# A change to a kernel

A Trainium2 kernel in raw Bass. Each change is traced through the code before it is run; then its result is given, and at the end why.

## The inputs

The reference program's inputs, by name, type and shape:

~~~text
L0_attn_x: float32 [8, 512, 128]
L0_attn_Wg: float32 [128, 128]
L0_attn_bg: float32 [128]
L0_attn_Wi: float32 [128, 128]
L0_attn_bi: float32 [128]
L0_attn_A: float32 [128]
L0_attn_Bp: float32 [128]
L0_attn_Cp: float32 [128]
L0_attn_Dp: float32 [128]
L0_attn_gamma: float32 [128]
L0_attn_beta: float32 [128]
L0_attn_Wfg: float32 [128, 128]
L0_attn_bfg: float32 [128]
L0_attn_Wfu: float32 [128, 128]
L0_attn_bfu: float32 [128]
L0_attn_Wfd: float32 [128, 128]
L0_attn_bfd: float32 [128]
L0_attn_Wo: float32 [128, 128]
L0_attn_bo: float32 [128]
L0_ffn_Wg: float32 [128, 12]
L0_ffn_Wup: float32 [12, 128, 512]
L0_ffn_bup: float32 [12, 512]
L0_ffn_Wdown: float32 [12, 512, 128]
L0_ffn_bdown: float32 [12, 128]
~~~

## The kernel

This version passes the check below. Parts that the changes do not touch are left out, as marked.

~~~python
from contextlib import ExitStack
import concourse.bass as bass
from concourse import mybir
F32 = mybir.dt.float32
BF16 = mybir.dt.bfloat16
F16 = mybir.dt.float16
U32 = mybir.dt.uint32
I32 = mybir.dt.int32
ALU = mybir.AluOpType
ACT = mybir.ActivationFunctionType
AX = mybir.AxisListType
P = 128
D = 128
HID = 512
C = HID // P
E = 12
EX = E + 1
K = 3
T = 4096
NTT = T // P
NS = NTT // 4
NPH = 4
SEQS = ((0, 1, 2, 3), (4, 5, 6, 7), (0, 1, 2), (3, 4, 5, 6, 7))
AT = tuple(4 * s[0] for s in SEQS)
NT = tuple(4 * len(s) for s in SEQS)
FULL = K * NT[0] + E
NTL = (FULL, K * NTT + E - 1 - FULL) + tuple((K * n * P + E * (P - 1)) // P for n in NT[2:])
NG = tuple((n + 3) // 4 for n in NTL)
TILE0 = tuple(sum(NTL[:n]) for n in range(NPH))
GROUP0 = tuple(sum(NG[:n]) for n in range(NPH))
MT, ML = max(NT), max(NTL)
HS = 3
FRONT = (HS, 3, 2, 3)
GA = tuple(-((E * (P - 1) - (K * (AT[1] * (n == 1) + 4 * f) - FULL * (n == 1)) * P) // P) // 4 for n, f in enumerate(FRONT))
NA = tuple(4 * g for g in GA)
GM = -((E * (P - 1) - K * NT[0] * P) // P) // 4
NM = 4 * GM
NF, NB = 4 * HS, NT[0] - 4 * HS
CAP = MT * P + P
ROWS = E * CAP + P
# ... lines 41 to 47 stand in the diff
NROW = 7
NR = 4
ZERO = NTT * P // 2
BEYOND = 16384.0
RSQRT_SEED = float(0x5F3759DF)
R2, R1, R0 = 0.375145406, -3.335914569, 5.001549558
COUNTS = "worked out on the chip from counts of at most a list's tokens"
TILES = [(n, k) for n in range(NPH) for k in range(NTL[n])]
GROUPS = [(n, g) for n in range(NPH) for g in range(NG[n])]
NI = len(TILES)
NSC = 8
def size(n, g):
    return min(4, NTL[n] - 4 * g)
def rank(s, p):
    return NS * p + s + 1
def listed(s, p):
    n = next(n for n in (2 * p, 2 * p + 1) if s in SEQS[n])
    return n, s - SEQS[n][0]
FIRST = [("P", "WC", 0), ("PA", "TF", 0), ("PA", "TF", 1), ("P", "L", 0), ("PA", "TF", 2), ("P", "L", 1), ("P", "L", 2),
         ("PA", "B", 0), ("A", "N", 0), ("A", "N", 1), ("A", "N", 2), ("PA", "TF", 3), ("P", "KA", 0),
         ("A", "KA", 0), ("A", "RS", 0), ("A", "GL", 0), ("P", "IA", 0), ("P", "L", 3)]
SECOND = [("P", "KB", 0, 1), ("V", "R3", 0, 1), ("A", "N", 3, 2), ("V", "R4", 0, 2), ("V", "R5", 0, 2), ("V", "R6", 0, 3),
          ("V", "R7", 0, 3), ("V", "R7", 1, 3), ("V", "R7", 2, 3), ("V", "R7", 3, 3), ("V", "R8", 3, 4), ("P", "IB", 0, 6), ("V", "R9", 0, 7), ("V", "R10", 0, 7),
          ("V", "R11", 0, 12)]
THIRD = [("V", "ST", 4, 4), ("V", "ST", 5, 5), ("V", "ST", 6, 6), ("V", "ST", 7, 7), ("V", "RT", 0, 8),
         ("PA", "T", 4, 5), ("PA", "T", 5, 6), ("PA", "T", 6, 7), ("PA", "T", 7, 8),
         ("PV", "L", 4, 6), ("PV", "L", 5, 7), ("PV", "L", 6, 8), ("PV", "L", 7, 9),
         ("A", "N", 4, 9), ("A", "N", 5, 10), ("A", "N", 6, 11), ("A", "N", 7, 12),
         ("V", "Q2", 0, 9), ("P", "KC", 0, 10), ("V", "Q3", 0, 11), ("V", "Q4", 0, 12), ("V", "Q5", 0, 13), ("V", "Q6", 0, 14),
         ("V", "Q7", 0, 15)]
THIRD += [("V", "Q8", s, 16 + s // 2) for s in range(NS)]
THIRD += [("V", "R8", s, 15 + s) for s in SEQS[1]]
THIRD += [("P", "IC", 0, 23), ("V", "Q10", 0, 24), ("V", "Q11", 0, 25), ("V", "Q12", 1, 28), ("V", "A1", 1, 29), ("V", "A2", 1, 29),
          ("V", "Q13", 1, 30), ("A", "Z", 1, 30), ("V", "Z1", 1, 31), ("V", "Z2", 1, 32), ("V", "Z3", 1, 33), ("V", "Y3", 1, 35)]
BIAS = [("V", "B3", 36), ("PA", "W0", 36), ("PAV", "W1", 38), ("S", "W1", 40)]
AHEAD = 4 * NXL
def scattered_by(g):
    if g < NM - 1:
        return max(0, 2 * (g - NM + 9))
    return 18 + max(0, (g - NM - 2) // 2)
SCATTERED = tuple(scattered_by(k + AHEAD) for k in range(NTL[0] - AHEAD))
CHAIN = [
    ("V", "G0", (8, 13, 19, 27, 54, 58, 65, 72)),
    ("V", "G2", (11, 17, 24, 28, 56, 62, 68, 74)),
    ("V", "S1", (11, 18, 25, 30, 57, 62, 69, 77)),
    ("A", "G", (13, 19, 26, 32, 58, 64, 71, 78)),
    ("PA", "A1", (14, 20, 27, 33, 59, 66, 72, 79)),
    ("PA", "A2", (15, 21, 28, 34, 60, 67, 73, 80)),
    ("V", "C1", (15, 21, 29, 34, 60, 68, 73, 80)),
    ("AV", "C2", (15, 22, 29, 35, 61, 68, 74, 81)),
    ("V", "C3", (15, 24, 31, 35, 61, 68, 74, 82)),
    ("P", "A3", (18, 26, 33, 39, 63, 69, 77, 83)),
    ("V", "S3", (19, 26, 33, 39, 65, 70, 78, 83)),
    ("V", "S3'", (19, 26, 33, 39, 65, 70, 78, 83)),
    ("A", "A3", (22, 28, 36, 42, 67, 72, 79, 84)),
    ("PA", "A4", (25, 30, 37, 44, 68, 73, 80, 85)),
    ("PA", "A5", (26, 32, 38, 45, 69, 74, 81, 86)),
    ("V", "U5", (26, 32, 39, 45, 69, 76, 82, 86)),
    ("PV", "A7", (28, 34, 40, 46, 72, 78, 83, 88)),
    ("PA", "T", (29, 35, 42, 48, 73, 79, 84, 89)),
    ("V", "N", (29, 35, 42, 49, 73, 79, 84, 89)),
    ("V", "N'", (30, 36, 42, 50, 73, 80, 84, 89)),
    ("PV", "L", (30, 37, 42, 50, 74, 80, 84, 89)),
    ("A", "N", (31, 38, 44, 50, 75, 81, 85, 89)),
    ("PV", "K", (33, 38, 44, 53, 75, 81, 86, 89)),
]
POOL = (("Y", 0), ("Y", 1), ("Y", 2), ("Y", 3), ("K", 0), ("K", 1), ("K", 2), ("Y", 4), ("Y", 5), ("Y", 6), ("Y", 7),
        ("K", 3), ("K", 4), ("K", 5), ("K", 6), ("K", 7))
TABLES_A = [("V", "A0", 0), ("V", "A1", 1), ("V", "A2", 2)]
TABLES_B = [("V", "Z0", 0), ("A", "Z", 1), ("V", "Z1", 1), ("V", "Z2", 2), ("V", "Z2'", 3), ("V", "Z3", 3), ("V", "Y0", 4), ("V", "Y1", 5),
            ("V", "Y2", 6), ("V", "Y3", 7)]
TABLES_AT = {2: (TILE0[1] + 38, TILE0[1] + 44), 3: (TILE0[1] + 87, TILE0[1] + 99)}
FETCHED = tuple(min(K * NT[2], 12 + k // 2) if k > 1 else 0 for k in range(NTL[3]))
LEFT = (K * (NT[3] - 4) * P + E * (P - 1)) // P
FINAL_AT = tuple(next(k + 8 for k in range(NTL[3]) if FETCHED[k] >= K * (t + 1)) for t in range(NT[2]))
def schedule():
    slots = {x: {i: [] for i in range(-1, NI)} for x in "PAVS"}
    def put(engines, i, kind, s, p):
        for x in engines:
            slots[x][i].append((kind, s, p))
    for engines, kind, s in FIRST:
        put(engines, -1, kind, s, 0)
    for engines, kind, s, at in SECOND + THIRD:
        put(engines, at, kind, s, 0)
    for engines, kind, at in BIAS:
        put(engines, at, kind, 0, 0)
    for s in range(NS):
        for engines, kind, at in CHAIN:
            put(engines, TILE0[1] + at[s], kind, s, 1)
    for x in range(E // 2):
        put("S", 30 + x, "P", 1, x)
    for n, (a, b) in TABLES_AT.items():
        for engines, kind, at in TABLES_A:
            put(engines, a + at, kind, n, 0)
        for engines, kind, at in TABLES_B:
            put(engines, b + at, kind, n, 0)
        for x in range(E // 2):
            put("S", b + 2 + x, "P", n, x)
    for t in range(NT[2]):
        put("V", TILE0[3] + FINAL_AT[t], f"F{t % 4}", t // 4, 1)
    return slots
SLOTS = schedule()
RING = {"WC": 1, "B": 1, "T": 1, "L": 1, "K": 1, "KA": 1, "KB": 1, "IA": 1, "IB": 1, "KC": 1, "IC": 1, "A1": 1, "A2": 2, "A3": 1, "A4": 1,
        "A5": 2, "A7": 1, "W0": 1, "W1": 1}
DRAIN = {("KB", 0): "VR4", ("IB", 0): "VR9", ("KC", 0): "VQ3", ("IC", 0): "VQ10", ("T", 0): "AT", ("L", 0): "VL", ("K", 0): "VK", ("A1", 0): "AA1",
         ("A2", 0): "AA2", ("A2", 1): "VC1", ("A3", 0): "AA3", ("A4", 0): "AA4", ("A5", 0): "AA5", ("A5", 1): "VU5",
         ("A7", 0): "VA7"}
PLACE = {(x,) + step: i for x in "AV" for i in range(NI) for step in SLOTS[x][i]}
def emptied(now, step, u):
    by = DRAIN.get((step[0], u))
    return max(now, PLACE[(by[0], by[1:]) + step[1:]]) if by and now >= 0 else now
def downs(i):
    return [i - 2, i - 1, i] if i == NI - 1 else [i - 2] if i >= 2 else []
def next_group(i):
    n, k = TILES[i]
    if n == 0 and k < 8:
        return 2 if k == 7 else None
    if k == (2 if n else 3):
        return GROUP0[n] + 1
    if k and k % 4 == 0 and k // 4 + 1 < NG[n]:
        return GROUP0[n] + k // 4 + 1
    return None
def tables_next(i):
    n, k = TILES[i]
    if n == 0 and k in (2, 6):
        return k // 4 + 1
    if k == NTL[n] - 2 and n + 1 < NPH:
        return GROUP0[n + 1]
    return next_group(i) if n or k > 7 else None
def weights_next(i):
    n, k = TILES[i]
    if k == NTL[n] - 3 and n + 1 < NPH:
        return GROUP0[n + 1]
    if k in (1, 5) and (n == 0 or k == 1):
        return GROUP0[n] + k // 4 + 1
# ... lines 183 to 194 left out
def ring():
# ... lines 196 to 205 left out
    for i in range(-1, NI):
        now = i
        if i >= 0:
            for n0, j in firsts(i)[0] + firsts(i)[1]:
                take(("X", GROUP0[n0] + j // 4, j % 4), 1)
            if next_group(i) is not None:
                take(("X", next_group(i), 0), 1)
        for step in SLOTS["P"][i]:
            take(step, RING.get(step[0], 0))
    return used, last
USED, LAST = ring()
AIR = 6
def pool_dmas():
    j = {}
    for k in range(AHEAD):
        j["x", k] = len(j)
    done = 0
    for k in range(NTL[0] - AHEAD):
        j["x", k + AHEAD] = len(j)
        while done < SCATTERED[k]:
            j["s", 1, done] = len(j)
            done += 1
    while done < K * NT[1]:
        j["s", 1, done] = len(j)
        done += 1
    for kind, s in POOL:
        n, q = listed(s, 1 if kind == "K" else 0)
        for x in range(4 * K * q, 4 * K * (q + 1)):
            j["s" if kind == "K" else "y", n, x] = len(j)
    got = 0
    for x in range(NTL[3]):
        while got < FETCHED[x]:
            j["y", 2, got] = len(j)
            got += 1
        j["k", x] = len(j)
    return j
NTH = pool_dmas()
BY_PE = ((3, 0, 4), (5, 0, 4), (7, 0, 2))
class Tick:
    def __init__(self, sem):
        self.sem, self.n = sem, 0
    def on(self, i):
        i.then_inc(self.sem, 1)
        self.n += 1
        return self.n
def macaron_kernel(nc, a, out):
    with ExitStack() as ctx:
        def sb(name, shape, dt=F32):
            return ctx.enter_context(nc.sbuf_tensor(name, shape, dt))
        def sem(name):
            return ctx.enter_context(nc.semaphore(name))
        psum = [ctx.enter_context(nc.psum_tensor(f"ps{i}", [P, 512], F32)) for i in range(8)]
        HB, YB = psum[0:2], psum[2:4]
        xs = [None] + [nc.dram_tensor(f"xs{n}", [ROWS, DX[n]], F32, kind="Internal").ap() for n in range(1, NPH)]
        xna = nc.dram_tensor("xna", [1 + ZERO, D], F32, kind="Internal").ap()
# ... lines 261 to 267 stand in the diff
        BD = sb("BD", [P, E * D])
        X = sb("X", [P, NTT, D])
        XN = sb("XN", [P, NTT, DXW])
        wfdT, wfo, scrap = sb("wfdT", [P, D]), sb("wfo", [P, D]), sb("scrap", [P, D])
        wgate, wgc, avg = sb("wgate", [P, E]), sb("wgc", [P, E]), scrap
        wat = {n: sb("w_" + n, [P, D]) for n in ("Wg", "Wi", "Wfg", "Wfu", "Wfd", "Wo")}
        vec = {n: sb("v_" + n, [P, 1]) for n in
               ("bg", "bi", "A", "Bp", "Cp", "Dp", "gamma", "beta", "bfg", "bfu", "bfd")}
        bgh, bfgh, cB, cD, bc = (sb(n, [P, 1]) for n in ("bgh", "bfgh", "cB", "cD", "bc"))
        ident = sb("ident", [P, P])
        LT = sb("LT", [P, P], BF16)
        ones = sb("ones", [P, P], BF16)
        ioei, ioe = sb("ioei", [P, EX], I32), sb("ioe", [P, EX])
        capi, cap = sb("capi", [P, EX], I32), sb("cap", [P, EX])
        ioci, ioc = sb("ioci", [P, NTT], I32), sb("ioc", [P, NTT])
        iotli, iotl = sb("iotli", [P, ML], I32), sb("iotl", [P, ML])
        toki, ytki = sb("toki", [P, NTT], I32), sb("ytki", [P, NT[3]], I32)
        iopi, iop = wfo[:, :].bitcast(I32), sb("iop", [P, P], F16)
        iotpi, iotp = sb("iotpi", [P, NTL[0]], I32), sb("iotp", [P, NTL[0]], F16)
        tok = sb("tok", [P, NTT])
        st6, mv = sb("st6", [P, NTT, 6]), sb("mv", [P, NTT, 2])
        v1, nr, na, nb = (sb(n, [P, NTT]) for n in ("v1", "nr", "na", "nb"))
        V, IX, WHO = sb("V", [P, NTT, 8]), sb("IX", [P, NTT, 8], U32), sb("WHO", [P, NTT, K])
        OH16 = sb("OH16", [P, NTT, K, E], BF16)
        OHf = OH16[:, :, :, :].rearrange("p t k e -> p (t k e)")
        MF1, run1, MG1 = (sb(n, [P, E, NF], BF16) for n in ("MF1", "run1", "MG1"))
        MF2, run2, MG2 = (sb(n, [P, E, NB], BF16) for n in ("MF2", "run2", "MG2"))
        MF3, run3, MG3 = (sb(n, [P, E, NT[1]], BF16) for n in ("MF3", "run3", "MG3"))
        CT, c3, c4 = sb("CT", [P, NTT, E]), sb("c3", [P, E]), sb("c4", [P, E])
        RR0 = sb("RR0", [P, E])
        MK, SL = sb("MK", [P, NTT, E]), sb("SL", [P, NTT, E])
        M16a = MK[:, :, :].bitcast(BF16)[:, :, 0:E]
        lim, lim1, lim2, lim3, lim4, limw, step1, step2, step3, step4, mixed, c7 = (sb(n, [P, E]) for n in (
            "lim", "lim1", "lim2", "lim3", "lim4", "limw", "step1", "step2", "step3", "step4", "mixed", "c7"))
        wB, remB, endB, basB, don1, don2, donC, remC, endC, basC, endR, basR = (sb(n, [P, EX]) for n in (
            "wB", "remB", "endB", "basB", "don1", "don2", "donC", "remC", "endC", "basC", "endR", "basR"))
        donW, remW, endW, basW, don4 = (sb(n, [P, EX]) for n in ("donW", "remW", "endW", "basW", "don4"))
        nt6, remL, endL, basL, dltL, stpL, c6 = donC, remC, endC, basC, basB, step3, mixed
        tk16, PS = sb("tk16", [P, NTT, K, E]), sb("PS", [P, NTT, K])
        MK2 = tk16[:, 0:NT[0], 0, :]
        PI, PM = sb("PI", [P, NTT, K], I32), sb("PM", [P, NTT, K], I32)
        PF, TF = sb("PF", [P, NTT, K]), sb("TF", [P, NTT, K])
        SG = sb("SG", [P, NTL[0]], U32)
        EFp, eip = sb("EFp", [1, NTL[0]]), sb("eip", [1, NTL[0]])
        gl = sb("gl", [P, 1])
        one = sb("one", [P, EX])
        pad = sb("pad", [P, DXW])
        bur = wfdT[0:E * C, :]
        bor = [sb(f"bor{i}", [1, D]) for i in range(2)] + [scrap[0:1, :]]
        bob = [sb(f"bob{i}", [1, D], BF16) for i in range(3)]
        BO3 = sb("BO3", [3, D], BF16)
        sT, tg, ag = ([sb(f"{n}{c}", [P, 512]) for c in range(NR)] for n in ("sT", "tg", "ag"))
        OH = OHf[:, 0:NR * K * 4 * E].rearrange("p (q k t e) -> p q k t e", k=K, t=4, e=E)
        M = [sb(f"M{c}", [P, E, 4], BF16) for c in range(NR)]
        run4, MC = sb("run4", [P, E, 4], BF16), [sb(f"MC{c}", [P, E, 4], BF16) for c in range(NR)]
# ... lines 323 to 330 left out
        WK = sb("WK", [P, NTT, K])
# ... lines 332 to 335 left out
        gt = MK[:, :, :].rearrange("p t e -> p (t e)").rearrange("p (e t) -> p e t", t=NTT)
# ... lines 337 to 344 left out
        xl = [sb(f"xl{i}", [P, 4, DXW]) for i in range(NXL)]
        xT = [sb(f"xT{i}", [P, 512]) for i in range(2)]
        hT = [sb(f"hT{i}", [P, HID]) for i in range(3)]
        Ys = [sb(f"Ys{i}", [P, 4, D]) for i in range(NYS)]
# ... lines 349 to 360 left out
        s_iota, s_id, s_lt, s_cst, s_bp, s_ac, s_but, s_bu, s_wcp = (sem(n) for n in (
            "s_iota", "s_id", "s_lt", "s_cst", "s_bp", "s_ac", "s_but", "s_bu", "s_wcp"))
# ... lines 363 to 368 left out
        s_air = [sem(f"s_air{j}") for j in range(AIR)]
# ... lines 370 to 375 left out
        s_ys = [sem(f"s_ys{i}") for i in range(NYS)]
# ... lines 377 to 386 left out
        def drained(use):
# ... lines 388 to 392 left out
            return {"T": (s_te, r), "L": (s_m, r), "K": (s_sx, s + 2), "KA": (s_ck, 2), "KB": (s_sl0, 2),
                    "IA": (s_sg, 1), "IB": (s_sg, 2), "KC": (s_sl0, 3), "IC": (s_sg, 3), "A1": (s_e1, c), "A2": ((s_a2, c), (s_c1, 2 * c - 1))[u % 2],
                    "A3": (s_n3, c), "A4": (s_e4, c), "A5": ((s_a5, s_u5)[u % 2], c), "A7": (s_X, c), "W0": (s_wt, 1),
                    "W1": (s_wb, 2), "B": (s_bu, 1), "WC": (s_wc, 2)}[kind]
        def landing(j):
            return s_air[j % AIR], 16 * (j // AIR + 1)
        def landings(js):
            return [landing(max(j for j in js if j % AIR == r)) for r in sorted({j % AIR for j in js})]
        def through(j):
            return landings(range(max(0, j - AIR + 1), j + 1))
# ... lines 403 to 410 left out
        def turned(n, x):
            m, j = GROUP0[n] + x // 4, x % 4
# ... lines 413 to 421 left out
        def stored(m):
            n, g = GROUPS[m]
            if n < 3:
                return [(s_ys[m % NYS], 16 * sum(len(homes(*GROUPS[x])) * (2 if GROUPS[x][1] == NG[GROUPS[x][0]] - 1 else 1)
                                                 for x in range(m % NYS, m + 1, NYS)))]
# ... lines 427 to 433 left out
        def _(e):
# ... lines 435 to 453 left out
            e.wait_ge(s_cst, 1)
            for to, signal in ((xna, s_xna), (xnb, s_xnb), (xnc, s_xnc)):
                e.dma_start(to[ZERO:ZERO + 1, :], pad[0:1, 0:D]).then_inc(signal, 16)
            e.dma_start(xna[NF * P:ZERO, :].rearrange("(t p) d -> p t d", p=P),
                        pad[:, 0:D].rearrange("p (o d) -> p o d", o=1).to_broadcast([P, ZERO // P - NF, D])).then_inc(s_xna, 16)
            for n in range(1, NPH):
                e.dma_start(xs[n][E * CAP:ROWS, :], pad[:, 0:DX[n]]).then_inc(s_pad[n], 16)
# ... lines 461 to 480 left out
                    e.wait_ge(s_row, g - NXL + 1)
                for j in range(size(n, g)):
                    e.dma_start(xl[m % NXL][:, j, 0:DX[n]], xs[n][bass.ds(at[j], P), :]
                                ).then_inc(s_xl[m % NXL] if g else s_x1[j], 16)
            def pads(n, x):
                if x % 2 == 0:
                    e.wait_ge(s_ep, n)
                    _, at = nc.values_load_multi_w_load_instructions(
                        eP[n][0:1, 2 * x:2 * x + 4], engines=(e.engine,), min_val=0, max_val=E * CAP - P,
                        skip_runtime_bounds_check_because=COUNTS)
                    for j in range(4):
                        pad_at[j] = at[j]
                for j in (0, 1):
                    e.dma_start(xs[n][bass.ds(pad_at[2 * (x % 2) + j], P), :], pad[:, 0:DX[n]]).then_inc(s_pad[n], 16)
            def bias3():
                for n in range(3):
                    e.wait_ge(s_bp, 2 * n + 1)
                    e.dma_start(BO3[n:n + 1, :], bob[n][:]).then_inc(s_b3, 16)
            def store_y(m):
                n, g = GROUPS[m]
                e.wait_ge(s_Y, TILE0[n] + 4 * g + size(n, g))
                for to, at in homes(n, g):
                    e.dma_start(ys[to].rearrange("(j p) d -> p j d", p=P)[:, 4 * at:4 * at + size(n, g), :],
                                Ys[m % NYS][:, 0:size(n, g), :]).then_inc(s_ys[m % NYS], 16)
            def store(g, a=0, b=4):
                e.dma_start(ov[:, 4 * g + a:4 * g + b, :], X[:, 4 * g + a:4 * g + b, :]).then_inc(s_out, 16)
            load_down(4, E)
            for q in SEQS[1]:
                load_x(q)
            for n in vec:
                e.dma_start(vec[n][:], a["attn_" + n].rearrange("(p o) -> p o", o=1)).then_inc(s_v, 16)
            for n in wat:
                e.dma_start(wat[n][:], a["attn_" + n]).then_inc(s_v, 16)
            for i, (n, k) in enumerate(TILES):
                if i == 4:
                    e.wait_ge(s_xn, 4)
                    spread_rows(xnb, 0, 4, s_xnb)
                    spread_rows(xnc, 0, 4, s_xnc)
                if i == 14:
                    e.wait_ge(s_xn, NS)
                    spread_rows(xnc, 4, 8, s_xnc)
                for step in SLOTS["S"][i]:
                    if step[0] == "W1":
                        bias3()
                    else:
                        pads(*step[1:])
                for q in range(2):
                    if n == 3 and k == FINAL_AT[4 * q + 3] + 4:
                        e.wait_ge(s_fin, q + 1)
                        store(q)
                m = GROUP0[n] + k // 4
                if n and k % 4 == 0 and k // 4 + 2 < NG[n]:
                    load_rows(m + 2)
                if n < 3 and k % 4 == 2 and k >= 4:
                    store_y(m - 1)
# ... lines 536 to 542 stand in the diff
            e.wait_ge(s_cb[3], 2)
            for w in through(NTH["k", LEFT - 1]):
                e.wait_ge(*w)
            for q in range(4):
                load_y(q)
            e.wait_ge(s_dn, NI)
            for m in range(len(GROUPS) - NYS, len(GROUPS)):
                for w in stored(m):
                    e.wait_ge(*w)
            load_y(4)
            e.wait_ge(s_fe, 1)
            store(3)
            e.wait_ge(s_fin, 4)
            store(4)
            e.wait_ge(s_fe, 2)
            store(5)
            e.wait_ge(s_fin, 5)
            store(6)
            e.wait_ge(s_fe, 3)
            store(7, 0, 2)
            e.wait_ge(s_fin, 6)
            store(7, 2, 4)
            e.wait_ge(s_out, 16 * (NS + 1))
        @block.gpsimd
        def _(e):
            po = Tick(s_pool)
            po.on(e.memset(ident[:], 0.0))
            e.wait_ge(s_pool, po.n)
            e.affine_select(out=ident[:], in_=ident[:], compare_op=ALU.not_equal, fill=1.0, base=0, pattern=[[-1, P]],
                            channel_multiplier=1).then_inc(s_id, 1)
            e.iota(ioei[:], [[1, EX]], base=0, channel_multiplier=0)
            e.iota(capi[:], [[CAP, EX]], base=0, channel_multiplier=0)
            e.iota(ioci[:], [[P, NTT]], base=0, channel_multiplier=0)
            e.iota(iotli[:], [[1, ML]], base=0, channel_multiplier=0)
            e.iota(iotpi[:], [[P, NTL[0]]], base=0, channel_multiplier=0)
            e.iota(iopi[:], [[1, P]], base=0, channel_multiplier=0)
            e.iota(ytki[:], [[K, NT[3]]], base=0, channel_multiplier=K * NT[3])
            e.iota(toki[:], [[P, NTT]], base=-ZERO, channel_multiplier=1).then_inc(s_iota, 1)
            po.on(e.memset(LT[:], 1.0))
            e.wait_ge(s_pool, po.n)
            po.on(e.affine_select(out=LT[:], in_=LT[:], compare_op=ALU.is_gt, fill=0.0, base=0, pattern=[[1, P]],
# ... lines 584 to 591 stand in the diff
                    e.wait_ge(s_xnb, 32)
                    e.wait_ge(s_sg, 2)
                if k == NM:
                    e.wait_ge(s_xnc, 48)
                    e.wait_ge(s_sg, 3)
                if m >= NXL:
                    e.wait_ge(s_xp, m - NXL + 1)
                j = NTH["x", k]
                if j >= AIR:
                    e.wait_ge(*landing(j - AIR))
                e.indirect_dma_start(
                    xl[m % NXL][:, k % 4, 0:D], None, xna if k < NA[0] else xnb if k < NM else xnc, bass.IndirectOffsetOnAxis(SG[:, k:k + 1], 0),
                    oob_is_err=False).then_inc(s_air[j % AIR], 16)
            def scatter_x(s, p, x):
                n, q = listed(s, p)
                t, k = 4 * q + x // K, x % K
                if x == 0:
                    e.wait_ge(s_xn, rank(s, p))
                    e.wait_ge(s_sx, s + 2 if p else 1)
                j = NTH["s", n, 4 * K * q + x]
                e.wait_ge(*landing(j - AIR))
                e.indirect_dma_start(
                    xs[n], bass.IndirectOffsetOnAxis(SX[n][:, k, t:t + 1], 0), XN[:, AT[n] + t, 0:DX[n]], None,
                    oob_is_err=False).then_inc(s_air[j % AIR], 16)
            def gather_y(n, t, k):
                s = SEQS[n][t // 4]
                if t == 0 and k == 0:
                    e.wait_ge(s_sy, n + 1)
                    for m in range(GROUP0[n + 1] - NYS, GROUP0[n + 1]):
                        for w in stored(m):
                            e.wait_ge(*w)
                before = 2 if n == 2 else s // 4
                if before and t % 4 == 0 and k == 0:
                    e.wait_ge(s_cb[s % 4], before)
                j = NTH["y", n, K * t + k]
                e.wait_ge(*landing(j - AIR))
                e.indirect_dma_start(
                    YG[:, (AT[n] + t) % 16, k, :], None, ys[n],
                    bass.IndirectOffsetOnAxis(SY[n][:, t // 4, k, t % 4:t % 4 + 1], 0),
                    oob_is_err=False).then_inc(s_air[j % AIR], 16)
            def scatter_y(k):
                n, g = 3, k // 4
                e.wait_ge(s_Y, TILE0[n] + k + 1)
                e.wait_ge(s_row, g + 1)
                j = NTH["k", k]
# ... lines 637 to 644 stand in the diff
                gather_x(k)
            done = 0
            for k in range(NTL[0] - AHEAD):
                gather_x(k + AHEAD)
                while done < SCATTERED[k]:
                    scatter_x(SEQS[1][done // (4 * K)], 0, done % (4 * K))
                    done += 1
            while done < K * NT[1]:
                scatter_x(SEQS[1][done // (4 * K)], 0, done % (4 * K))
                done += 1
            for kind, s in POOL:
                if kind == "K":
                    for x in range(4 * K):
                        scatter_x(s, 1, x)
                else:
                    n, q = listed(s, 0)
                    for t in range(4 * q, 4 * q + 4):
                        for k in range(K):
                            gather_y(n, t, k)
            got = 0
            for x in range(NTL[3]):
                while got < FETCHED[x]:
                    gather_y(2, got // K, got % K)
                    got += 1
                scatter_y(x)
        @block.tensor
        def _(e):
            wd_at = {}
            def bank(step, u=0):
                b, before = USED[step][u]
                if before:
                    e.wait_ge(*drained(before))
                return psum[b]
            def turn4(ps, src):
                for j in range(4):
                    i = e.transpose(ps[:, j * P:(j + 1) * P], src[j], ident[:])
                return i
            def side(step):
                kind, s, p = step
                q, r, c = s % NR, rank(s, p), s + 1
                xrq = [XN[:, 4 * s + j, 0:D] for j in range(4)]
                if kind == "T":
                    e.wait_ge(*((s_X, c) if p else (s_x[s], 16)))
                    turn4(bank(step), [X[:, 4 * s + j, :] for j in range(4)]).then_inc(s_tp, 1)
                elif kind == "TF":
                    e.wait_ge(s_x[s], 16)
                    turn4(psum[s], [X[:, 4 * s + j, :] for j in range(4)]).then_inc(s_tp, 1)
                elif kind == "WC":
                    e.wait_ge(s_wg, 16)
                    e.wait_ge(s_wc, 1)
                    e.matmul(bank(step)[:, 0:E], avg[:], wgate[:], start=True, stop=True).then_inc(s_wcp, 1)
                elif kind == "B":
                    e.wait_ge(s_bur, 16)
                    e.transpose(bank(step)[:, 0:E * C], bur[:], ident[0:E * C, 0:E * C]).then_inc(s_but, 1)
                elif kind == "L":
# ... lines 700 to 718 left out
                elif kind in ("IA", "IB", "IC"):
                    inv = bank(step)
                    a, b, tiles, before = {"IA": (0, NA[0], NF, 0), "IB": (NA[0], NM, NT[0], HS),
                                           "IC": (NM, NTL[0], NTT, HS + 4)}[kind]
# ... lines 723 to 738 left out
                elif kind == "A1":
                    e.wait_ge(s_n1, c)
                    turn4(bank(step), xrq).then_inc(s_t1, 1)
                elif kind == "A2":
# ... lines 743 to 745 left out
                elif kind == "A3":
                    e.wait_ge(s_c2, c)
                    turn4(bank(step), [sT[q][:, j * P:(j + 1) * P] for j in range(4)]).then_inc(s_t3, 1)
                elif kind == "A4":
                    e.wait_ge(s_n3, c)
                    turn4(bank(step), xrq).then_inc(s_t4, 1)
                elif kind == "A5":
# ... lines 753 to 764 left out
                elif kind == "A7":
# ... lines 766 to 786 left out
            def turn_first(n, x):
                m, j = GROUP0[n] + x // 4, x % 4
# ... lines 789 to 798 left out
            def up(i):
                n, k = TILES[i]
                m, j = GROUP0[n] + k // 4, k % 4
# ... lines 802 to 809 left out
            def down(i):
                n, k = TILES[i]
                r = wd_at.pop((GROUP0[n] + k // 4, k % 4))
# ... lines 813 to 852 left out
        def _(e):
# ... lines 854 to 859 left out
            def weight(i):
# ... lines 861 to 863 left out
                e.activation(WT[i % NW][:], WU[:, :, bass.ds(wu_at.pop((GROUP0[n] + k // 4, k % 4)), D)], ACT.Copy
                             ).then_inc(s_wt0, 1)
            def side(step):
# ... lines 867 to 876 left out
                elif kind == "T":
                    e.wait_ge(s_tp, r)
                    e.activation(sT[q][:], ps[0][:], ACT.Copy).then_inc(s_te, 1)
                elif kind == "G":
# ... lines 881 to 887 left out
                elif kind == "N":
# ... lines 889 to 896 left out
                elif kind == "A1":
                    e.wait_ge(s_t1, c)
                    e.activation(sT[q][:], ps[0][:], ACT.Copy).then_inc(s_e1, 1)
                elif kind in ("A2", "A5"):
                    e.wait_ge(*((s_g2, c) if kind == "A2" else (s_g5, c)))
                    half, whole = (bgh, vec["bg"]) if kind == "A2" else (bfgh, vec["bfg"])
                    e.wait_ge(s_ac, 1)
                    e.activation(tg[q][:], ps[0][:], ACT.Tanh, bias=half[:, 0:1], scale=0.5)
                    e.activation(ag[q][:], ps[0][:], ACT.Identity, bias=whole[:, 0:1]).then_inc(
                        s_a2 if kind == "A2" else s_a5, 1)
                elif kind == "C2":
                    e.wait_ge(s_c1, 2 * c)
                    e.activation(ag[q][:], tg[q][:], ACT.Copy, scale=cD[:, 0:1]).then_inc(s_du, 1)
                elif kind == "A3":
# ... lines 911 to 916 left out
                elif kind == "A4":
# ... lines 918 to 955 left out
            def turn_first(n, x):
                m, j = GROUP0[n] + x // 4, x % 4
# ... lines 958 to 966 left out
            def gelu(i):
                n, k = TILES[i]
                b = b_at.pop((GROUP0[n] + k // 4, k % 4))
# ... lines 970 to 978 left out
            for step in SLOTS["A"][-1]:
# ... lines 980 to 985 left out
            for i in range(NI):
# ... lines 987 to 996 left out
                if k < 2 and n:
                    m = GROUP0[n] - 1
# ... lines 999 to 1001 left out
                    for to, at in homes(n - 1, g):
                        e.dma_start(ys[to].rearrange("(j p) d -> p j d", p=P)[:, 4 * at + a:4 * at + b, :],
                                    Ys[m % NYS][:, a:b, :]).then_inc(s_ys[m % NYS], 16)
# ... lines 1005 to 1010 left out
                for step in SLOTS["A"][i]:
# ... lines 1012 to 1032 left out
        def _(e):
            dv = Tick(s_dv)
            bd_at = {}
            def stat(t, src):
                dv.on(e.bn_stats(st6[:, t, :], src))
# ... lines 1038 to 1092 left out
            def side(step):
# ... lines 1094 to 1096 left out
                if kind == "N":
# ... lines 1098 to 1100 left out
                elif kind == "N'":
# ... lines 1102 to 1104 left out
                elif kind == "RT":
                    spread(NT[0], NTT)
                    root(NT[0], NTT, 1e-5, s_l0)
                elif kind == "L" and p == 0:
                    chosen(s)
                elif kind == "L":
                    lg = ps[0]
                    v, ix = V[:, 4 * s:4 * s + 4, :], IX[:, 4 * s:4 * s + 4, :]
# ... lines 1113 to 1152 left out
                elif kind in ("G0", "G2"):
                    combine2(s, int(kind[1]))
                elif kind == "S1":
                    norm(s, 1e-5, s_l1)
                elif kind == "C1":
                    i2 = psum[USED[("A2", s, p)][1][0]]
# ... lines 1159 to 1163 left out
                elif kind == "C2":
                    e.wait_ge(s_c1, 2 * c)
                    dv.on(e.tensor_tensor_scan(sT[q][:], vec["A"][:, 0:1].to_broadcast([P, 512]), tg[q][:], 0.0,
                                               ALU.mult, ALU.add))
                elif kind == "C3":
# ... lines 1169 to 1171 left out
                elif kind == "S3":
                    t3 = psum[USED[("A3", s, p)][0][0]]
# ... lines 1174 to 1176 left out
                elif kind == "S3'":
                    norm(s, 1e-3, s_l3)
                elif kind == "U5":
                    i5 = psum[USED[("A5", s, p)][1][0]]
# ... lines 1181 to 1185 left out
                elif kind == "A7":
# ... lines 1187 to 1216 left out
            def tables(kind, n):
# ... lines 1218 to 1230 left out
                elif kind == "A1":
                    experts(n, enda, 0, NA[n])
                elif kind == "A2":
                    steps(n, 0, NA[n])
                    entries(n, 0, NA[n])
                    e.tensor_scalar(eR[n][:, 0:NA[n]], RR[:, 0:NA[n]], dlta[0:1, 0:1], float(E * CAP), ALU.subtract,
# ... lines 1237 to 1265 left out
                elif kind == "Z3":
                    entries(n, NA[n], NTL[n])
                    e.tensor_scalar(eR[n][:, NA[n]:NTL[n]], RR[:, NA[n]:NTL[n]], dlt[0:1, 0:1], float(E * CAP),
# ... lines 1269 to 1374 left out
            def chosen(q):
                lg = psum[USED[("L", q, 0)][0][0]]
                e.wait_ge(s_lg, q + 1)
                for j in range(4):
                    i = e.max(V[:, 4 * q + j, :], lg[:, j * E:(j + 1) * E])
                dv.on(i)
                e.wait_ge(s_dv, dv.n)
                for j in range(4):
                    i = e.max_index(IX[:, 4 * q + j, :], V[:, 4 * q + j, :], lg[:, j * E:(j + 1) * E])
# ... lines 1384 to 1461 left out
            def first():
# ... lines 1463 to 1507 left out
                e.tensor_scalar(SG[:, 0:NA[0]], psum[USED[("IA", 0, 0)][0][0]][:, 0:NA[0]], float(ZERO), None, ALU.add
# ... lines 1509 to 1517 left out
            def second(kind, s):
# ... lines 1519 to 1563 left out
                elif kind == "R9":
                    e.wait_ge(s_inv, 2)
                    e.tensor_scalar(SG[:, NA[0]:NM], psum[USED[("IB", 0, 0)][0][0]][:, 0:NM - NA[0]], float(ZERO), None, ALU.add
# ... lines 1567 to 1571 left out
                elif kind == "Q2":
                    e.wait_ge(s_m, NS)
                    counted(MF3, run3, MG3, NT[0], NTT)
                elif kind == "Q3":
# ... lines 1576 to 1586 left out
                    spots(a, NTT)
                    e.tensor_copy(SX[1][:].rearrange("p k t -> p t k"), PS[:, a:]).then_inc(s_sx, 1)
                elif kind == "Q4":
# ... lines 1590 to 1598 left out
                    above(nte, cnt, NTT)
                    above(donW, c7, NTT)
# ... lines 1601 to 1661 left out
                elif kind == "Q6":
                    e.wait_ge(s_dv, dv.n)
                    spots(0, NTT)
                elif kind == "Q7":
                    parts(NTT)
# ... lines 1667 to 1673 left out
                elif kind == "Q10":
                    e.wait_ge(s_inv, 3)
                    e.tensor_scalar(SG[:, NM:], psum[USED[("IC", 0, 0)][0][0]][:, 0:NTL[0] - NM], float(ZERO), None, ALU.add
# ... lines 1677 to 1698 left out
            def logits(n):
                a, t = AT[n], NT[n]
                dv.on(e.tensor_tensor(dV[:, 0:t], V[:, a:a + t, 0:K], V[:, a:a + t, 0:1].to_broadcast([P, t, K]), ALU.subtract))
# ... lines 1702 to 1708 left out
                e.wait_ge(s_dv, dv.n)
                dv.on(e.reciprocal(rV[:, 0:t], sV[:, 0:t]))
                e.wait_ge(s_dv, dv.n)
                dv.on(e.scalar_tensor_tensor(
                    WK[:, a:a + t], eV[:, 0:t], 0.5, rV[:, 0:t].rearrange("p (t o) -> p t o", o=1).to_broadcast([P, t, K]),
                    ALU.mult, ALU.mult))
            def turn_x(m):
                n, g = GROUPS[m]
                k = size(n, g)
                e.wait_ge(*tables_of(n, g))
                for j, v in enumerate(table(e, eD, n, g, D * (E - 1))):
                    bd_at[(m, j)] = v
            def rows(m):
                n, g = GROUPS[m]
                k = size(n, g)
                if n == 3:
                    if g:
                        for w in landed(m):
                            e.wait_ge(*w)
                    else:
                        for j in range(4):
                            e.wait_ge(*first_landed(n, j))
                    dv.on(e.tensor_tensor(
                        eq[:, 0:k, :], xl[m % NXL][:, 0:k, D + 1:D + K],
                        EF[n][:, 4 * g:4 * g + k].rearrange("p (j o) -> p j o", o=1).to_broadcast([P, k, 2]), ALU.is_equal))
                    e.wait_ge(s_dv, dv.n)
                    dv.on(e.scalar_tensor_tensor(dk[:, 0:k], eq[:, 0:k, 1], 2.0, eq[:, 0:k, 0], ALU.mult, ALU.add))
                    e.wait_ge(s_dv, dv.n)
                    if g >= NROW:
                        for w in stored(m - NROW):
                            e.wait_ge(*w)
                    e.tensor_tensor(row[g % NROW][:, 0:k], dk[:, 0:k], xl[m % NXL][:, 0:k, DXW - 1], ALU.add
                                    ).then_inc(s_row, 1)
            def bias_down(i):
                n, k = TILES[i]
                e.wait_ge(s_dn, i + 1)
                m = GROUP0[n] + k // 4
                if k % 4 == 0 and m >= NYS:
                    for w in stored(m - NYS):
                        e.wait_ge(*w)
                e.tensor_tensor(Ys[m % NYS][:, k % 4, :], YB[i % 2][:, 0:D], BD[:, bass.ds(bd_at.pop((m, k % 4)), D)],
                                ALU.add).then_inc(s_Y, 1)
            e.memset(avg[:], 1.0 / P).then_inc(s_wc, 1)
            e.memset(one[:], 1.0)
            e.memset(gl[:], 0.0)
            e.memset(nte[:], 0.0)
            e.memset(nfa[:], 0.0)
            e.memset(wB[:], 0.0)
            e.memset(donC[:], 0.0)
            e.memset(donW[:], 0.0)
            for of in (run1, run2, run3, run4):
                dv.on(e.memset(of[:], 1.0))
            e.wait_ge(s_dv, dv.n)
            for of in (run1, run2, run3, run4):
# ... lines 1763 to 1770 stand in the diff
            e.tensor_scalar(capt[:], capi[:, 0:E], 1.0 / P, None, ALU.mult)
            e.tensor_copy(ioc[:], ioci[:])
            e.tensor_copy(iop[:], iopi[:])
            e.tensor_copy(iotp[:], iotpi[:])
            dv.on(e.tensor_scalar(tok[:], toki[:], 0.0, None, ALU.is_ge))
            e.wait_ge(s_dv, dv.n)
            dv.on(e.tensor_tensor(tok[:], tok[:], toki[:], ALU.add))
            dv.on(e.tensor_copy(iotl[:], iotli[:]))
            first()
            turn_x(0)
            e.wait_ge(s_bd, 16)
            for i in range(NI):
                for x in downs(i):
                    bias_down(x)
                if tables_next(i) is not None:
                    turn_x(tables_next(i))
                if TILES[i] == (3, 1):
                    rows(GROUP0[3])
                elif TILES[i][0] == 3 and next_group(i) is not None:
                    rows(next_group(i))
                for step in SLOTS["V"][i]:
                    side(step)
            def last(s, a, b):
                y = YL[s - 3]
                e.wait_ge(s_fy[s - 3], 16)
                for k in range(K):
                    for j in range(a, b):
                        if k:
                            e.wait_ge(s_dv, dv.n - (b - a - 1))
                        i = e.scalar_tensor_tensor(X[:, 4 * s + j, :], y[:, j, k, :], WK[:, 4 * s + j, k:k + 1],
                                                   X[:, 4 * s + j, :], ALU.mult, ALU.add)
                        if k == K - 1 and j == b - 1:
                            i.then_inc(s_fin, 1)
                        else:
                            dv.on(i)
            last(4, 0, 4)
            last(6, 0, 4)
            last(7, 2, 4)
_ATTN = ["Wg", "bg", "Wi", "bi", "A", "Bp", "Cp", "Dp", "gamma", "beta", "Wfg", "bfg", "Wfu", "bfu", "Wfd", "bfd",
         "Wo", "bo"]
_INS = ["L0_attn_x"] + [f"L0_attn_{n}" for n in _ATTN] + [f"L0_ffn_{n}" for n in ("Wg", "Wup", "bup", "Wdown", "bdown")]
def kernel(**inputs):
    import numpy as _np
    import concourse.bacc as _bacc
    from concourse import mybir as _mybir
    from concourse.bass_utils import run_bass_kernel_spmd as _run
    nc = _bacc.Bacc("TRN2", target_bir_lowering=False, num_devices=1)
    arrays, args = {}, {}
    for name in _INS:
        x = _np.ascontiguousarray(inputs[name])
        arrays[f"in_{name}_dram"] = x
        key = "x" if name == "L0_attn_x" else name[3:]
        args[key] = nc.dram_tensor(f"in_{name}_dram", x.shape, _mybir.dt.from_np(x.dtype), kind="ExternalInput").ap()
    out = nc.dram_tensor("out_0_dram", (8, 512, 128), _mybir.dt.float32, kind="ExternalOutput").ap()
# ... lines 1825 to 1827 left out
~~~

## The check

Each version is built for the chip and then run in the instruction-level simulator with its race detector on. The run must end, and the outputs must be finite and agree with the reference within bounds. A version can fail by a data race, a semaphore race, a deadlock, NaN or inf, wrong values, a read of memory that it has not written, or a refusal by the build. The simulator fills memory that was never written with NaN and refuses most reads of bytes that still belong to an earlier tile. The race detector takes semaphore waits and drains, with what follows from them, as order. Queue order serves between TensorE's matmuls and transposes, except in the row-tile case below; on another engine it does not order a compute instruction's write after an earlier compute instruction's read, whatever the distance. It also counts as data races, when nothing orders them, two engines on one PSUM bank and 32-partition quadrant, reads included; two matmuls from different row tiles of one tiling mode into one bank and quadrant; and two Pool instructions in which different Q7 cores both read or both write the same 16 partitions, the cores being counted from each operand's start partition. A wait on an engine's compute instruction covers its earlier compute instructions. Most reads of SBUF or PSUM bytes last written under another tensor's name are refused, padding included.

## Change 1, to the kernel above

~~~diff
--- before.py
+++ after.py
@@ -41,7 +41,7 @@
 DXW = D + 4
 DX = (D, D, D, DXW)
 YROWS = (NTL[0] * P, (NTL[0] - NM + NTL[1]) * P, NTL[2] * P)
-OUTSIDE = 1.0e5
+OUTSIDE = float(K * NT[3] * P + (K + 1) * NTT * P // 2)
 NW = 3
 NXL = 3
 NYS = 4
@@ -261,7 +261,7 @@
         xnb = nc.dram_tensor("xnb", [1 + ZERO, D], F32, kind="Internal").ap()
         xnc = nc.dram_tensor("xnc", [1 + T, D], F32, kind="Internal").ap()
         ys = [nc.dram_tensor(f"ys{n}", [YROWS[n], D], F32, kind="Internal").ap() for n in range(NPH - 1)]
-        yk = nc.dram_tensor("yk", [K * NT[3] * P, D], F32, kind="Internal").ap()
+        yk = nc.dram_tensor("yk", [K * NT[3] * P + (K + 1) * P, D], F32, kind="Internal").ap()
         WU, WD = sb("WU", [P, C, E * D]), sb("WD", [P, E, HID])
         WT = [sb(f"WT{i}", [P, C, D]) for i in range(NW)]
         BU = sb("BU", [P, E * C])
@@ -536,7 +536,7 @@
                 if n + 1 < NPH and k in (NTL[n] - 4, NTL[n] - 3):
                     load_rows(GROUP0[n + 1] + k - (NTL[n] - 4))
             def load_y(q):
-                src = yk.rearrange("(p t k) d -> p t k d", t=NT[3], k=K)
+                src = yk[0:K * NT[3] * P, :].rearrange("(p t k) d -> p t k d", t=NT[3], k=K)
                 e.dma_start(YL[q], src[:, 4 * q:4 * q + 4, :, :]).then_inc(s_fy[q], 16)
             e.wait_ge(s_fin, 3)
             store(2)
@@ -584,8 +584,6 @@
                                   channel_multiplier=-1))
             e.wait_ge(s_pool, po.n)
             e.memset(ones[:], 1.0).then_inc(s_lt, 1)
-            a_top, x_top, row_top, k_top = (e.to_reg(n) for n in (ZERO, T, E * CAP - 1, K * NT[3] * P - 1))
-            y_top = [e.to_reg(n - 1) for n in YROWS]
             def gather_x(k):
                 m = k // 4
                 if k == NA[0]:
@@ -637,8 +635,7 @@
                 e.wait_ge(*landing(j - AIR))
                 e.indirect_dma_start(
                     yk, bass.IndirectOffsetOnAxis(row[g % NROW][:, k % 4:k % 4 + 1], 0),
-                    Ys[(GROUP0[n] + g) % NYS][:, k % 4, :], None,
-                    bounds_check=k_top, oob_is_err=False).then_inc(s_air[j % AIR], 16)
+                    Ys[(GROUP0[n] + g) % NYS][:, k % 4, :], None, oob_is_err=False).then_inc(s_air[j % AIR], 16)
             e.wait_ge(s_xna, 16 * (HS + 2))
             e.wait_ge(s_sg, 1)
             for k in range(AHEAD):
@@ -1763,8 +1760,8 @@
                 dv.on(e.memset(of[:, :, 0:1], 0.0))
             dv.on(e.memset(pad[:], 0.0))
             e.wait_ge(s_dv, dv.n)
-            e.memset(pad[:, DXW - 1:DXW], OUTSIDE).then_inc(s_cst, 1)
             e.wait_ge(s_iota, 1)
+            e.tensor_scalar(pad[:, DXW - 1:DXW], toki[:, 0:1], float(K + 1), OUTSIDE, ALU.mult, ALU.add).then_inc(s_cst, 1)
             e.tensor_copy(XN[:, AT[3]:AT[3] + NT[3], DXW - 1], ytki[:])
             e.tensor_copy(ioe[:], ioei[:])
             e.tensor_copy(cap[:], capi[:])
~~~

### Trace

1. Hunks in order.
   - `OUTSIDE` changes from 1.0e5 to `K * NT[3] * P + (K + 1) * NTT * P // 2`.
   - DRAM tensor `yk` grows by `(K + 1) * P` rows.
   - `load_y` slices `yk` to its first `K * NT[3] * P` rows before the rearrange.
   - The registers `a_top`, `x_top`, `row_top`, `k_top` and `y_top` go.
   - `scatter_y` loses `bounds_check=k_top`.
   - The last column of `pad` is no longer a memset of a constant but a VectorE `tensor_scalar` of `toki[:, 0:1]`, placed after `e.wait_ge(s_iota, 1)`. It still increments `s_cst`.

2. Constants. `SEQS` has lengths 4, 4, 3, 5, so NT = (16, 16, 12, 20) and NTT = 32. K * NT[3] * P = 3 * 20 * 128 = 7680. (K + 1) * NTT * P // 2 = 4 * 32 * 128 / 2 = 8192. `OUTSIDE` is 15872. `yk` has 7680 + 512 = 8192 rows.

3. The value in the pad column. `e.iota(toki[:], [[P, NTT]], base=-ZERO, channel_multiplier=1)` with ZERO = 2048 gives p - 2048 in column 0. Times 4 that is 4p - 8192, and plus 15872 it is 7680 + 4p. Partition 0 holds 7680 and partition 127 holds 8188. All these are integers below 2^24, so the fp32 arithmetic is exact.

4. Can a pad row land out of bounds without the check? `rows` forms `dk = 2 * eq1 + eq0`, at most 3, and adds `xl[..., DXW - 1]`. The largest index is 8188 + 3 = 8191, the last row of `yk`. For real rows the column comes from `ytki`, K * (20p + t) at most 3 * (2540 + 19) = 7677, and a correct `dk` of 0 to 2 keeps it below 7680. Bounds hold.

5. Is the new VectorE instruction legal and ordered? It has one int32 SBUF input, two immediates and an fp32 output, the same kind as `tensor_scalar(capt[:], capi[:, 0:E], ...)`. The write of `pad[:]` by the memset is counted by `dv.on` and waited on `s_dv` before the column is overwritten. `toki` is written by the last iota of its run, the one that carries `s_iota`, and that wait now stands in front. The Pool queue reaches that iota after waiting only on `s_pool` in the printed lines, so the later `s_cst` cannot form a cycle there. SyncE reads `pad` after `e.wait_ge(s_cst, 1)`, which covers the new writer. This place holds.

6. Removed registers. The printed `gather_x`, `scatter_x` and `gather_y` pass no `bounds_check`, and `scatter_y` was the one printed user of `k_top`. No wait goes with the removed line. Whether a left-out line names one is not shown.

7. `load_y`. The slice has 7680 rows, so `(p t k)` with t = 20 and k = 3 gives p = 128 as before. The spare rows are never read, so what they hold cannot reach `out`.

8. Duplicates within one scatter. A tile that ends an expert's list holds real rows and then `pad` rows 0, 1, 2 and on, because `pads` copies all 128 rows of `pad` in order at the list's end. Their targets 7680 + 4p + dk lie in separate groups of four, so one DMA names no spare row twice.

9. Duplicates between scatters. In the old code a pad row's index was 100000 or more, above `k_top` = 7679, and `oob_is_err=False` dropped the write, so no two scatters shared a row. Now each pad row is really written. Pad row p goes to 7680 + 4p + dk whichever tile it sits in. Two tiles holding pad row p with equal dk write the same 512 bytes of `yk`. The question is whether something orders those two DMAs.

10. How often does that arise? NTL[3] = (7680 + 12 * 127) // 128 = 9204 // 128 = 71 tiles, so 9088 rows for 7680 real ones: 1408 pad rows. The tile count is the bound for the worst remainders, so with ordinary routing about 66 tiles are used and the last few are spare. The tables that place spare tiles are left out, but the region `xs[n][E * CAP:ROWS]` filled with `pad` and the `float(E * CAP)` operand in the printed part of `eR` point at tiles made wholly of `pad`. Such neighbours share an expert entry, hence dk, and write all 128 of the same rows. Partial tiles too: pad row p has D + 1 and D + 2 columns of 0.0 from the memset, so dk is 0 for every expert code other than 0, and twelve list ends in 71 tiles lie fewer than six tiles apart on average.

11. What orders `scatter_y(k)` against `scatter_y(k + 1)`? The waits are `s_Y` (bias added by VectorE), `s_row` (indices ready) and `e.wait_ge(*landing(j - AIR))` with AIR = 6. By hand for the end: FETCHED reaches K * NT[2] = 36 at x = 48, so from there no `gather_y` stands between scatters and j rises by one a tile. Scatter 70 waits for the landing of scatter 64; scatters 65 to 69 may still be in flight. Scatter 69 waits for 63. `bias_down` waits for `stored(m - NYS)`, a buffer released four groups earlier, and `rows` for `m - NROW`; both are farther back than six tiles. First trips: scatters 0 and 1 are also bound only to j - 6, but their tiles are likely full of real rows.

12. Could the Pool queue itself give the order? All these DMAs leave the Pool queue. The Trainium skill's page "DMA: Bandwidth & Descriptors" says that two DMAs through one engine or queue are not ordered for their writes and that only the full completion count is. So queue order does not close it: scatters 66 to 70, when their tiles hold pads, write the same DRAM rows with no order.

13. Does harmlessness of the data matter? The spare rows are never read, so no value is wrong, and pad inputs are zero columns, which keeps the stored numbers finite. The check counts two unordered writes to the same rows all the same, DRAM included.

14. Weighing. Bounds, arithmetic, the new operand and the `s_cst` order hold. The fault is write against write on `yk` rows 7680 to 8191 between scatters fewer than six apart, met in phase 3 wherever two such tiles carry pad rows, most plainly in its last tiles. It depends on routing only through how many tiles carry pads. The remaining doubt is how the detector sees rows of an indirect write. The forecast is a data race.

Verdict before the run: it fails with a data race (chance of passing: 17 in 100).

### Result

The version failed with a data race.

~~~text
RaceCondition: Single-core race (core 0)
WRITE(yk) without proper synchronization with prior op WRITE(yk) that updates s_air0 to 1056, but this WRITE only waited on s_air0 >= 1040. Both are SDMA packets (numbered per (queue, engine) ring, over the whole run, in the order their producers registered them): prior is packet #390 on SWDGE queue 0 (qPoolDynamic) engine 3; current is packet #391 on SWDGE queue 0 (qPoolDynamic) engine 11: different SDMA engines of one queue, and nothing but a waited semaphore orders packets across engines. Remedy: wait the earlier DMA's semaphore before issuing the later one, or keep every packet of one dest [cut]
Prior Instruction I-3648 :  PL DMACopy out=[dt.float32@yk_set:[[128, 8192], [1, 128]]] in=[dt.float32@Ys0_set+256:[[512, 128], [1, 128]], dt.uint32@row6_set+2:[[4, 128], [1, 1]], R[Pool_last_index_3646]] queue=qPoolDynamic mode=Copy oob_is_err=False cce_op=AluOpType.bypass single_packet=False ant_dge_precooked=False  update:S[s_air0]+=16
Current Instruction I-3654 :  PL DMACopy out=[dt.float32@yk_set:[[128, 8192], [1, 128]]] in=[dt.float32@Ys0_set+384:[[512, 128], [1, 128]], dt.uint32@row6_set+3:[[4, 128], [1, 1]], R[Pool_last_index_3652]] queue=qPoolDynamic mode=Copy oob_is_err=False cce_op=AluOpType.bypass single_packet=False ant_dge_precooked=False  update:S[s_air1]+=16
~~~

## Trying a fix

Steps 9 to 12 found it. The prior WRITE(yk), I-3648, is scatter 54 (j = 390, s_air0 to 1056); the current I-3654 is scatter 55, knowing only s_air0 >= 1040. The message's remedy is cut. Every scatter needs its predecessor's landing, whatever the routing.

~~~diff
--- before.py
+++ after.py
@@ -634,4 +634,6 @@
                 j = NTH["k", k]
                 e.wait_ge(*landing(j - AIR))
+                if k:
+                    e.wait_ge(*landing(NTH["k", k - 1]))
                 e.indirect_dma_start(
                     yk, bass.IndirectOffsetOnAxis(row[g % NROW][:, k % 4:k % 4 + 1], 0),
~~~

Each scatter into yk now follows the full landing of the one before, so all writes of the spare rows form one chain. The awaited DMA is already issued, so no cycle arises. At k = 2 its landing is older than j - 6, yet later increments were ordered after it. Within one tile the rows 7680 + 4p + dk stay distinct, and load_y stays below 7680. A fault in left-out lines is the remaining risk, and a small one. Chance of passing: 90 in 100.

The patched version passed the check.

The run confirms that the missing order between scatters was the fault; the patched version was not run on a chip. The patch cures it for the check but adds more order than needed. "Every scatter needs its predecessor's landing, whatever the routing" is too strong: scatters naming disjoint rows need none, and separate spare rows for tiles in flight would also serve. It gives up the overlap of up to six scatters and keeps the whole change.

## Why change 1 failed

The deciding rule is in the message and on the Trainium skill's page "DMA: Bandwidth & Descriptors": one queue does not order writes across DMA engines, and only a waited semaphore does. Before the change the same waits were enough, because a pad row's index lay above `k_top`, its write was dropped, and the scatters wrote real rows alone. A chip's result would not be harmed, since `load_y` never reads the spare rows (not run).

On a chip. Only the checker objects to this; by the code and the pages no harm to the result on a chip follows (not run).

The trace in hindsight. The forecast was right. Steps 9, 11 and 12 hold and decided it. Step 10's "about 66 tiles are used" and its tiles made wholly of `pad` are guesses resting on left-out tables. Step 14's "most plainly in its last tiles" is a ranking; the reported pair comes earlier. Its claim that the fault depends on routing "only through how many tiles carry pads" is too narrow: by step 9 the tiles must also hold the same pad row with equal `dk`, and by step 11 their scatters must be fewer than six DMAs apart. At least 60 tiles are needed for 7680 rows, so partial tiles at list ends, which step 10 also named, are the likely pair. The result settles the doubt over how the checker sees rows of an indirect write: it reports this pair, while the passing kernel's scatters with the same waits go unreported. The patched version passed with the spare rows kept, which fits a fault of order and not of bounds.

To carry over. When dropped out-of-range scatter rows are instead sent to spare rows, check whether two scatters in flight can name the same spare row, because one DMA queue does not order their writes even if nobody reads those rows.
